# A change to a kernel

A Trainium2 kernel in raw Bass. Each change is traced through the code before it is run; then its result is given, and at the end why.

## The inputs

From the reference program:

~~~python
kernel_name = 'mk_dlrm_tower_d1_rec_r8_f5af3c'
~~~

The reference program's inputs, by name, type and shape:

~~~text
dense_ctx: float32 [2048, 16]
ids: int32 [2048, 27]
tbl_0: float32 [1000, 128]
tbl_1: float32 [1250, 128]
tbl_2: float32 [1000, 128]
tbl_3: float32 [1000, 128]
tbl_4: float32 [1250, 128]
tbl_5: float32 [1250, 128]
tbl_6: float32 [125000, 128]
tbl_7: float32 [12500, 128]
tbl_8: float32 [1250, 128]
tbl_9: float32 [12500, 128]
tbl_10: float32 [1250, 128]
tbl_11: float32 [1250, 128]
tbl_12: float32 [1250, 128]
tbl_13: float32 [1250, 128]
tbl_14: float32 [1250, 128]
tbl_15: float32 [12500, 128]
tbl_16: float32 [1000, 128]
tbl_17: float32 [12500, 128]
tbl_18: float32 [1000, 128]
tbl_19: float32 [12500, 128]
tbl_20: float32 [1000, 128]
tbl_21: float32 [1250, 128]
tbl_22: float32 [12500, 128]
tbl_23: float32 [1000, 128]
tbl_24: float32 [1000, 128]
tbl_25: float32 [1000, 128]
tbl_26: float32 [1000, 128]
W_top1: float32 [367, 512]
b_top1: float32 [512]
W_top2: float32 [512, 256]
b_top2: float32 [256]
W_top3: float32 [256, 1]
~~~

## The kernel

This version passes the check below. Parts that the changes do not touch are left out, as marked.

~~~python
from contextlib import ExitStack
import numpy as np
import concourse.bass as bass
from concourse import mybir
F32 = mybir.dt.float32
F32R = mybir.dt.float32r
I32 = mybir.dt.int32
ALU = mybir.AluOpType
ACT = mybir.ActivationFunctionType
P = 128
B, NF, D, CTX = 2048, 27, 128, 16
H1, H2 = 512, 256
TILES = 2
PAIRS = B // (TILES * P)
W = TILES * P
SIZES = [1000, 1250, 1000, 1000, 1250, 1250, 125000, 12500, 1250, 12500, 1250, 1250, 1250, 1250,
         1250, 12500, 1000, 12500, 1000, 12500, 1000, 1250, 12500, 1000, 1000, 1000, 1000]
MM_ROWS, CH = 1000, 8
MP = MM_ROWS // CH
NM = 10
MM_TABLES = [f for f in range(NF) if SIZES[f] == MM_ROWS][:NM]
XR, XCH, XHALVES = 1250, 10, 2
XH = XCH // XHALVES
X = SIZES.index(XR)
IDS_TABLES = MM_TABLES + [X]
GATHERED = [f for f in range(NF) if f not in IDS_TABLES]
NG = len(GATHERED)
SLOTS = GATHERED + IDS_TABLES
PARTS = 2
OH = 4
EMB_STAGES = 6
NE = NM + XHALVES
ACT_ONEHOTS = (3, 6)
LOOK_TABLES = 2
LOOK = NM // LOOK_TABLES
TR = [range(0, 4), range(4, 8), range(8, 12), range(12, 16)]
NT = len(TR)
BUILT = NM - len(ACT_ONEHOTS)
XJOB = LOOK
JOBS = LOOK + 1 + TILES * NT
EMB_BANKS = 4
BANK = [k % EMB_BANKS for k in range(JOBS)]
BY_DVE = (LOOK + 1) * [0] + TILES * [0, 1, 0, 1]
DVE_JOBS = sum(BY_DVE)
ACT_JOBS = JOBS - DVE_JOBS
IDS = [range(0, 2), range(2, OH), range(OH, NM + 1)]
CALLS_AFTER = [{3: 6}, {3: 8}]
def ids_part(k):
    return sum(k >= part.stop for part in IDS)
def row_job(t, k):
    return LOOK + 1 + t * NT + k
NJ = NF - 1
Q, G = 4, 32
SHIFTS, RUN = NF // 2, 9
PAIRS_CH = SHIFTS * RUN
KCH = NF // RUN
CTX_CH = [P - PAIRS_CH, CTX - (P - PAIRS_CH), 0]
K1 = [PAIRS_CH + n for n in CTX_CH]
JEXT = NF + SHIFTS
SLOT = NF
COLS = 32
MLP_JOBS = 6
BANKS = 2
N1, N2 = H1 // P, H2 // P
LAST_LAYERS = [("z", 0), ("h1", 0), ("h2", 0), ("z", 1), ("y", 0), ("h1", 1), ("h2", 1), ("y", 1)]
def first_layer_rows():
    rows = []
    for c in range(KCH):
# ... lines 69 to 75 left out
def dlrm_tower(nc, ids, ids_mm, ident_in, dense_ctx, tables, W1, b1, W2, b2, W3, out):
    with ExitStack() as ctx:
        def sb(name, shape, dt):
            return ctx.enter_context(nc.sbuf_tensor(name, shape, dt))
        def ps(name, shape):
            return ctx.enter_context(nc.psum_tensor(name, shape, F32))
        def sem(name):
            return ctx.enter_context(nc.semaphore(name))
        def sb_view(tile, first, dims, start=0, count=P):
            full = tile[:]
            pitch = full.ap[0][0]
            return bass.AP(full.tensor, start * pitch + first, [[pitch, count], *dims])
        ident = sb("ident", [P, P], F32)
        row_of = sb("row_of", [P, CH + XCH], F32)
        row_of_i = sb("row_of_i", [P, CH + XCH], I32)
        w1_sb = sb("w1_sb", [P, KCH, H1], F32)
        w2_sb = sb("w2_sb", [P, N1, H2], F32)
        w3_sb = sb("w3_sb", [P, N2], F32)
        b1_sb = sb("b1_sb", [P, N1], F32)
        b2_sb = sb("b2_sb", [P, N2], F32)
# ... lines 96 to 100 left out
        ids_b = sb("ids_b", [P, NM + 1, W], I32)
        onehot = sb("onehot", [P, OH, CH, W], F32R)
# ... lines 103 to 105 left out
        zT = sb("zT", [P, KCH, W], F32)
        h1 = sb("h1", [P, N1, W], F32)
        h2 = sb("h2", [P, N2, W], F32)
        y = sb("y", [1, W], F32)
        y_last = sb("y_last", [1, W], F32)
        stage = [sb_view(embT, t * (P * SLOT + COLS - NF) + k * CH * D, [[1, CH * D]])
                 for t in range(TILES) for k in range(EMB_STAGES // TILES)] + [
            turned[:, 0:CH * D], sb_view(h1, 0, [[1, CH * D]]),
            sb_view(w1_sb, 0, [[1, CH * D]]), sb_view(w2_sb, 0, [[1, CH * D]])]
        x_stage = turned[:, 0:XCH * D]
        emb_ps = [ps(f"emb_ps{k}", [P, 512]) for k in range(EMB_BANKS)]
        gram_ps = ps("gram_ps", [P, G * COLS])
        mlp_ps = [ps(f"mlp_ps{k}", [P, 512]) for k in range(2)]
# ... lines 119 to 129 left out
        s_row = sem("s_row")
        s_pad = sem("s_pad")
        s_idx = [sem(f"s_idx{t}") for t in range(TILES)]
        s_ids = [sem(f"s_ids{h}") for h in range(len(IDS))]
        s_ctx = sem("s_ctx")
        s_rows = [[sem(f"s_rows{t}_{k}") for k in range(NT)] for t in range(TILES)]
        pool_waited = sem("pool_waited")
        gathers_written = sem("gathers_written")
        sp_waited = sem("sp_waited")
        s_onehot = sem("s_onehot")
        s_away = sem("s_away")
        onehot_act = sem("onehot_act")
        s_looked = sem("s_looked")
        emb_filled = sem("emb_filled")
        emb_act = sem("emb_act")
        emb_dve = sem("emb_dve")
        gram_filled = sem("gram_filled")
        s_turned = sem("s_turned")
        s_ext = sem("s_ext")
        s_z = sem("s_z")
        mlp_filled = sem("mlp_filled")
        mlp_moved = sem("mlp_moved")
        s_out = sem("s_out")
        def past(eng, s, value):
            if not (isinstance(value, int) and value <= 0):
                eng.wait_ge(s, value)
        def sweep(eng, body):
            body(0, True, False)
            with eng.Fori(1, PAIRS - 1) as p:
                body(p, False, False)
            body(PAIRS - 1, False, True)
        def wait_moved(eng, p, job):
            by_dve = sum(BY_DVE[:job + 1])
            if BY_DVE[job]:
                eng.wait_ge(emb_dve, p * DVE_JOBS + by_dve)
            else:
                eng.wait_ge(emb_act, p * ACT_JOBS + job + 1 - by_dve)
        def looked(p, k):
            if isinstance(p, int) and p == 0:
                return k + 1
            return p * (LOOK + 1) + k
        def slot_free(eng, p, e):
            if e % LOOK_TABLES:
                eng.wait_ge(emb_filled, p * JOBS + e // LOOK_TABLES + 1)
            else:
                eng.wait_ge(s_looked, looked(p, e // LOOK_TABLES))
# ... lines 176 to 187 left out
        def load_in_two(eng, dst, src, landed):
            n = src.shape[0]
            for a, b in ((0, n // 16 * 16), (n // 16 * 16, n)):
                if a < b:
                    eng.dma_start(dst[a:b, :], src[a:b, :]).then_inc(landed, 16)
        block = ctx.enter_context(nc.Block())
        @block.sync
        def _(sp):
            def load_ids(p, h):
                a, b = IDS[h].start, IDS[h].stop
                src = ids_mm[bass.ds(p, 1), a * W:b * W].rearrange("one n -> (one n)")
                sp.dma_start(ids_b[:, a:b, :].rearrange("p f w -> p (f w)"), src.partition_broadcast(P)
                             ).then_inc(s_ids[h], 16)
            def ids_read(p, h):
                if isinstance(p, int) and p == 0:
                    done = IDS[h].stop if h < 2 else NM
                    sp.wait_ge(onehot_act, sum(f < done for f in ACT_ONEHOTS))
                    sp.wait_ge(s_onehot, done - sum(f < done for f in ACT_ONEHOTS))
                else:
                    sp.wait_ge(s_onehot, BUILT + (p - 1) * NE + (IDS[h].stop if h < 2 else NE))
            def load_idx(p, t):
                sp.dma_start(idx[:, t, :], ids[bass.ts(p * TILES + t, P), :]).then_inc(s_idx[t], 16)
            def load_table(k):
                src = tables[MM_TABLES[k]].rearrange("(p c) d -> p (c d)", c=CH)
                load_in_two(sp, stage[k], src, s_stage[k])
            def store_y(p, y):
                sp.dma_start(out[bass.ts(p, W), :].rearrange("n o -> o n"), y[:]).then_inc(s_out, 16)
            sp.sem_inc(s_out, 16)
            load_idx(0, 0)
# ... lines 217 to 242 left out
            def body(p, first, last):
                if not last and not first:
                    for h in range(2):
                        ids_read(p, h)
                        load_ids(p + 1, h)
                if first:
                    sp.wait_ge(s_pad, 1)
                past(sp, mlp_filled, (p - 1) * MLP_JOBS + TILES)
                src = dense_ctx[bass.ts(p, W), :].rearrange("(t p) c -> p t c", p=P)
                for c in range(KCH):
                    if CTX_CH[c]:
                        at = sum(CTX_CH[:c])
                        sp.dma_start(z[:, :, c, PAIRS_CH:PAIRS_CH + CTX_CH[c]], src[:, :, at:at + CTX_CH[c]]
                                     ).then_inc(s_ctx, 16)
                if not last:
                    for t in range(TILES):
                        for k in range(NT):
                            sp.wait_ge(s_rows[t][k], (p + 1) * 16 * len(TR[k]))
                            sp.sem_inc(sp_waited, 1)
                        if first:
                            sp.wait_ge(s_x, 16 * TILES)
                        load_idx(p + 1, t)
                        if t == 0:
                            ids_read(p, 2)
                            load_ids(p + 1, 2)
                if not first:
                    sp.wait_ge(mlp_moved, BANKS + p * MLP_JOBS)
                    store_y(p - 1, y)
            sweep(sp, body)
            sp.wait_ge(mlp_moved, BANKS + (PAIRS - 1) * MLP_JOBS + len(LAST_LAYERS))
            store_y(PAIRS - 1, y_last)
            sp.wait_ge(s_out, (PAIRS + 1) * 16)
        @block.gpsimd
        def _(pool):
            pool.iota(row_of_i[:, 0:CH], [[1, CH]], base=0, channel_multiplier=CH).then_inc(s_rowi, 1)
            pool.iota(row_of_i[:, CH:], [[1, XCH]], base=0, channel_multiplier=XCH).then_inc(s_rowi, 1)
            def one_queued(n):
                past(pool, gathers_written, n - 1)
# ... lines 281 to 303 left out
            def body(p, first, last):
                extra = 0 if first else TILES
                for t in range(TILES):
                    pool.wait_ge(s_idx[t], (p + 1) * 16)
                    for k in range(NT):
                        past(pool, emb_filled, (p - 1) * JOBS + row_job(t, k) + 1)
                        pool.sem_inc(pool_waited, 1)
                        keep_step(p, t, k)
                        for n in TR[k]:
                            f = GATHERED[n]
                            one_queued((p * TILES + t) * NG + n + (TILES if first and t else extra))
                            pool.indirect_dma_start(rows[:, t, n, :], None, tables[f],
                                                    bass.IndirectOffsetOnAxis(idx[:, t, f:f + 1], 0),
                                                    engine_sem=gathers_written
                                                    ).then_inc(s_rows[t][k], 16)
                    if first and t == 0:
                        pool.wait_ge(s_idx[1], 16)
                        for t2 in range(TILES):
                            one_queued(NG + t2)
                            pool.indirect_dma_start(x_rows[:, t2, :], None, tables[X],
                                                    bass.IndirectOffsetOnAxis(idx[:, t2, X:X + 1], 0),
                                                    engine_sem=gathers_written
                                                    ).then_inc(s_x, 16)
            sweep(pool, body)
        @block.scalar
        def _(act):
            def split_high(k):
                act.wait_ge(s_stage[k], 32)
                nc.scalar.activation(parts[0:MP, k, 0, :], stage[k][0:MP, :], ACT.Copy).then_inc(s_high, 1)
            def split_x_high():
                act.wait_ge(s_x_stage, 32)
                nc.scalar.activation(x_parts[0:MP, 0, :], x_stage[0:MP, :], ACT.Copy).then_inc(s_x_high, 1)
            def make_onehot(f):
                act.wait_ge(s_row, 1)
                act.wait_ge(s_ids[ids_part(f)], 16)
                if f >= OH:
                    slot_free(act, 0, f - OH)
                for c in range(CH):
                    nc.scalar.activation(onehot[:, f % OH, c, :], ids_b[:, f, :], ACT.Abs,
                                         bias=row_of[:, c:c + 1], scale=-1.0).then_inc(s_away, 1)
                act.wait_ge(s_away, CH * (ACT_ONEHOTS.index(f) + 1))
                nc.scalar.activation(onehot[:, f % OH], onehot[:, f % OH].bitcast(F32), ACT.Relu,
                                     bias=1.0, scale=-1.0).then_inc(onehot_act, 1)
            def move_lookup(p, k):
                act.wait_ge(emb_filled, p * JOBS + k + 1)
                if isinstance(p, int) and p == 0 and k == 0:
                    act.wait_ge(s_low, EMB_STAGES)
                nc.scalar.activation(*lookup_views(k), ACT.Copy).then_inc(emb_act, 1)
            def move_x(p):
                act.wait_ge(emb_filled, p * JOBS + XJOB + 1)
                nc.scalar.activation(*x_views(), ACT.Copy).then_inc(emb_act, 1)
            def move_rows(p, t, k):
                act.wait_ge(emb_filled, p * JOBS + row_job(t, k) + 1)
                nc.scalar.activation(*row_views(t, k), ACT.Copy).then_inc(emb_act, 1)
            def move_z(p, t):
                act.wait_ge(mlp_filled, p * MLP_JOBS + t + 1)
                nc.scalar.activation(zT[:, :, t * P:(t + 1) * P],
                                     mlp_ps[t][:, 0:KCH * P].rearrange("k (c b) -> k c b", c=KCH),
                                     ACT.Copy).then_inc(mlp_moved, 1)
            def bias_relu(dst, bias, p, job, ns):
                act.wait_ge(mlp_filled, p * MLP_JOBS + job + 1)
                for m, n in enumerate(ns):
                    last = nc.scalar.activation(dst[:, n, :], mlp_ps[job % 2][:, m * W:(m + 1) * W], ACT.Relu,
                                                bias=bias[:, n:n + 1])
                last.then_inc(mlp_moved, 1)
            def move_y(p):
                act.wait_ge(mlp_filled, (p + 1) * MLP_JOBS)
                act.wait_ge(s_out, (p + 1) * 16)
                nc.scalar.activation(y[:], mlp_ps[1][0:1, 0:W], ACT.Copy).then_inc(mlp_moved, 1)
            def last_layers(kind, t):
                job = LAST_LAYERS.index((kind, t))
                act.wait_ge(mlp_filled, (PAIRS - 1) * MLP_JOBS + job + 1)
                src, cols = mlp_ps[job % 2], bass.ts(t, P)
                if kind == "z":
                    done = nc.scalar.activation(zT[:, :, cols], src[:, 0:KCH * P].rearrange("k (c b) -> k c b", c=KCH),
                                                ACT.Copy)
                elif kind == "y":
                    done = nc.scalar.activation(y_last[:, cols], src[0:1, 0:P], ACT.Copy)
                else:
                    dst, bias, count = (h1, b1_sb, N1) if kind == "h1" else (h2, b2_sb, N2)
                    for n in range(count):
                        done = nc.scalar.activation(dst[:, n, cols], src[:, bass.ts(n, P)], ACT.Relu,
                                                    bias=bias[:, n:n + 1])
                done.then_inc(mlp_moved, 1)
            def layers(p, step):
                if step == 0:
                    move_z(p, 1)
                elif step == 1:
                    act.wait_ge(s_const, 16 * 4)
                    bias_relu(h1, b1_sb, p, 2, (0, 1))
                elif step == 2:
                    bias_relu(h1, b1_sb, p, 3, (2, 3))
                elif step == 3:
                    bias_relu(h2, b2_sb, p, 4, (0, 1))
                else:
                    move_y(p)
            act.sem_inc(mlp_moved, BANKS)
            for k in range(NM):
                if k in ACT_ONEHOTS:
                    make_onehot(k)
                split_high(k)
                if k >= NM - 2:
                    move_lookup(0, k - NM + 2)
            def body(p, first, last):
                for k in range(2 if first else 0, LOOK):
                    move_lookup(p, k)
                    if not first and k == 0:
                        layers(p - 1, 0)
                    if not first and k == 2:
                        layers(p - 1, 1)
                move_x(p)
                for t in range(TILES):
                    for k in range(NT):
                        if not BY_DVE[row_job(t, k)]:
                            if last and t and k == NT - 2:
                                layers(p - 1, 3)
                                layers(p - 1, 4)
                                last_layers("z", 0)
                            move_rows(p, t, k)
                    if not first and not (last and t):
                        layers(p - 1, 2 + t)
                    if first and t == 0:
                        split_x_high()
                if not last:
                    if not first:
                        layers(p - 1, 4)
                    move_z(p, 0)
            sweep(act, body)
            for kind, t in LAST_LAYERS[1:]:
                last_layers(kind, t)
        @block.vector
        def _(dve):
            def split_low(k):
                dve.wait_ge(s_stage[k], 32)
                dve.wait_ge(s_high, k + 1)
                nc.vector.tensor_tensor(parts[0:MP, k, 1, :], stage[k][0:MP, :],
                                        parts[0:MP, k, 0, :].bitcast(F32), ALU.subtract).then_inc(s_low, 1)
            def split_x_low():
                dve.wait_ge(s_x_stage, 32)
                dve.wait_ge(s_x_high, 1)
                nc.vector.tensor_tensor(x_parts[0:MP, 1, :], x_stage[0:MP, :],
                                        x_parts[0:MP, 0, :].bitcast(F32), ALU.subtract).then_inc(s_x_low, 1)
            def make_onehot(k):
                dve.wait_ge(s_ids[ids_part(k)], 16)
                if k >= OH:
                    slot_free(dve, 0, k - OH)
                for c in range(CH):
                    last = nc.vector.tensor_scalar(onehot[:, k % OH, c, :], ids_b[:, k, :], row_of[:, c:c + 1], None,
                                                   ALU.is_equal)
                last.then_inc(s_onehot, 1)
            def make_two(p, k):
                dve.wait_ge(s_ids[ids_part(k)], (p + 1) * 16)
                if k >= OH:
                    slot_free(dve, p, k + 1 - OH)
                else:
                    held = NM if isinstance(p, int) and p == 1 else NE
                    slot_free(dve, p - 1, [e for e in range(held) if e % OH == k + 1][-1])
                for c in range(CH):
                    last = nc.vector.tensor_scalar(onehot[:, k % OH:k % OH + LOOK_TABLES, c, :],
                                                   ids_b[:, k:k + LOOK_TABLES, :], row_of[:, c:c + 1], None,
                                                   ALU.is_equal)
                last.then_inc(s_onehot, LOOK_TABLES)
            def make_half(p, h):
                slot_free(dve, p, NM + h - OH)
# ... lines 468 to 472 left out
            def move_rows(p, t, k):
                dve.wait_ge(emb_filled, p * JOBS + row_job(t, k) + 1)
                nc.vector.tensor_copy(*row_views(t, k)).then_inc(emb_dve, 1)
            def flip(p, t):
                dve.wait_ge(gram_filled, p * TILES + t + 1)
                past(dve, s_z, p * TILES + t)
                nc.vector.transpose(turned[:, 0:NJ * G], gram_ps[:].rearrange("p (g j) -> p j g", g=G)[:, 0:NJ, :]
                                    ).then_inc(s_turned, 1)
            def fill_z(p, t):
                dve.wait_ge(s_turned, p * TILES + t + 1)
                nc.vector.tensor_copy(turned[:, NF * 32:], turned[:, 0:SHIFTS * 32]).then_inc(s_ext, 1)
                nc.vector.tensor_copy(sb_view(turned, NJ * 32 + NJ - SHIFTS, [[1, SHIFTS]]),
                                      sb_view(turned, (NJ - SHIFTS) * 32 + NJ, [[32, SHIFTS]])
                                      ).then_inc(s_ext, 1)
                dve.wait_ge(s_ext, (p * TILES + t + 1) * 2)
                src = sb_view(turned, 32, [[33 * RUN, KCH], [32, SHIFTS], [33, RUN]])
                dst = z[:, t, :, 0:PAIRS_CH].rearrange("b c (s r) -> b c s r", r=RUN)
                nc.vector.tensor_copy(dst, src).then_inc(s_z, 1)
            dve.memset(z[:, :, 1:, PAIRS_CH:], 0.0).then_inc(s_pad, 1)
            dve.wait_ge(s_rowi, 2)
            nc.vector.tensor_copy(row_of[:], row_of_i[:]).then_inc(s_row, 1)
            dve.memset(embT[:, :, P * SLOT:], 0.0).then_inc(s_pad, 1)
            dve.wait_ge(s_row, 1)
            make_onehot(0)
            make_onehot(1)
            split_low(0)
            split_low(1)
            make_onehot(2)
            split_low(2)
            split_low(3)
            for k in range(OH, NM):
                if k not in ACT_ONEHOTS:
                    make_onehot(k)
                split_low(k)
            def body(p, first, last):
                if not first:
                    flip(p - 1, 1)
                    fill_z(p - 1, 1)
                    for k in range(OH, NM, LOOK_TABLES):
                        make_two(p, k)
                    for h in range(XHALVES):
                        make_half(p, h)
                if not last and not first:
                    make_two(p + 1, 0)
                for t in range(TILES):
                    for k in range(NT):
                        if BY_DVE[row_job(t, k)]:
                            if last and t and k == 3:
                                fill_z(p, 0)
                            move_rows(p, t, k)
                    if t and not last:
                        fill_z(p, 0)
                    if first and t == 0:
                        split_x_low()
                        dve.wait_ge(s_x_low, 1)
                    if first and t:
                        make_two(p + 1, 0)
                    if not last and not first and t == 0:
                        make_two(p + 1, LOOK_TABLES)
                    if t == 0:
                        flip(p, 0)
                if first:
                    make_two(p + 1, LOOK_TABLES)
            sweep(dve, body)
            flip(PAIRS - 1, 1)
            fill_z(PAIRS - 1, 1)
        @block.tensor
        def _(pe):
            def bank_free(p, job):
                before = [j for j in range(job) if BANK[j] == BANK[job]]
                if before and not before[-1] < row_job(1, 0) <= job:
                    wait_moved(pe, p, before[-1])
            def lookup(p, k):
                bank_free(p, k)
                for m in range(LOOK_TABLES):
                    f = k * LOOK_TABLES + m
                    if isinstance(p, int) and p == 0:
                        pe.wait_ge(s_high, f + 1)
                        if f in ACT_ONEHOTS:
                            pe.wait_ge(onehot_act, ACT_ONEHOTS.index(f) + 1)
                        else:
                            pe.wait_ge(s_onehot, sum(k not in ACT_ONEHOTS for k in range(f + 1)))
                    elif m == 0:
                        pe.wait_ge(s_onehot, BUILT + (p - 1) * NE + f + LOOK_TABLES)
                    for part in range(PARTS):
                        if part and isinstance(p, int) and p == 0:
                            pe.wait_ge(s_low, f + 1)
                        for c in range(CH):
                            last = nc.tensor.matmul(emb_ps[BANK[k]][:, m * W:(m + 1) * W],
# ... lines 562 to 564 left out
                                                    stop=(c == CH - 1 and part == PARTS - 1))
                    last.then_inc(emb_filled if m else s_looked, 1)
            def lookup_x(p):
                bank_free(p, XJOB)
                pe.wait_ge(s_x_low, 1)
                for h in range(XHALVES):
                    pe.wait_ge(s_onehot, BUILT + (p - 1) * NE + NM + h + 1)
                    for part in range(PARTS):
                        for c in range(XH):
                            at = (h * XH + c) * D
# ... lines 575 to 586 left out
            def transpose_rows(p, t, k):
                bank = emb_ps[BANK[row_job(t, k)]]
                bank_free(p, row_job(t, k))
                pe.wait_ge(s_rows[t][k], (p + 1) * 16 * len(TR[k]))
                for m, n in enumerate(TR[k]):
                    done = nc.tensor.transpose(bank[:, m * P:(m + 1) * P], rows[:, t, n, :], ident[:])
                done.then_inc(emb_filled, 1)
            def gram(p, t, gs=range(G)):
                if 0 in gs:
                    emb_moved(p, t)
                    past(pe, s_turned, p * TILES + t)
                for g in gs:
                    for q in range(Q):
                        at = (g * Q + q) * SLOT
                        last = nc.tensor.matmul(gram_ps[q * COLS:(q + 1) * COLS, g * COLS:g * COLS + NJ],
                                                embT[:, t, at:at + COLS], embT[:, t, at:at + NJ],
                                                start=True, stop=True)
                if G - 1 in gs:
                    last.then_inc(gram_filled, 1)
            def transpose_z(p, t):
                pe.wait_ge(s_z, p * TILES + t + 1)
                pe.wait_ge(s_ctx, (p + 1) * 16 * sum(n > 0 for n in CTX_CH))
                pe.wait_ge(mlp_moved, p * MLP_JOBS + t + 1)
                for c in range(KCH):
                    last = nc.tensor.transpose(mlp_ps[t][:, c * P:(c + 1) * P], z[:, t, c, :], ident[:])
                last.then_inc(mlp_filled, 1)
# ... lines 613 to 622 left out
            def first_layer_rest(p, call):
                first_layer(p, 1, call)
            def second_layer(p, call):
# ... lines 626 to 630 left out
                if call == N2 * N1 - 1:
                    done.then_inc(mlp_filled, 1)
            def third_layer(p):
                pe.wait_ge(mlp_moved, BANKS + p * MLP_JOBS + 5)
                for m in range(N2):
                    done = nc.tensor.matmul(mlp_ps[1][0:1, 0:W], w3_sb[:, m:m + 1], h2[:, m, :],
                                            start=(m == 0), stop=(m == N2 - 1))
                done.then_inc(mlp_filled, 1)
            def last_layers(kind, t, ns=range(N1)):
                job, cols = LAST_LAYERS.index((kind, t)), bass.ts(t, P)
                dst = mlp_ps[job % 2]
                source = {"h1": "z", "h2": "h1", "y": "h2"}.get(kind)
                before = max(job - BANKS, LAST_LAYERS.index((source, t)) if source else job - BANKS)
                pe.wait_ge(mlp_moved, BANKS + (PAIRS - 1) * MLP_JOBS + before + 1)
                if kind == "z":
                    pe.wait_ge(s_z, (PAIRS - 1) * TILES + t + 1)
                    if t == 0:
                        pe.wait_ge(s_ctx, PAIRS * 16 * sum(n > 0 for n in CTX_CH))
                    for c in range(KCH):
                        done = nc.tensor.transpose(dst[:, c * P:(c + 1) * P], z[:, t, c, :], ident[:])
                elif kind == "h1":
                    for n in ns:
                        for c in range(KCH):
                            done = nc.tensor.matmul(dst[:, bass.ts(n, P)], w1_sb[0:K1[c], c, n * P:(n + 1) * P],
                                                    zT[0:K1[c], c, cols], start=(c == 0), stop=(c == KCH - 1))
                elif kind == "h2":
                    for m in range(N2):
                        for n in range(N1):
                            done = nc.tensor.matmul(dst[:, bass.ts(m, P)], w2_sb[:, n, m * P:(m + 1) * P],
                                                    h1[:, n, cols], start=(n == 0), stop=(n == N1 - 1))
                else:
                    for m in range(N2):
                        done = nc.tensor.matmul(dst[0:1, 0:P], w3_sb[:, m:m + 1], h2[:, m, cols],
                                                start=(m == 0), stop=(m == N2 - 1))
                if kind != "h1" or N1 - 1 in ns:
                    done.then_inc(mlp_filled, 1)
            def emb_moved(p, t):
                done = [row_job(t, k) for k in range(NT)]
                wait_moved(pe, p, max(j for j in done if BY_DVE[j]))
                wait_moved(pe, p, max(j for j in done if not BY_DVE[j]))
            def lookups(p, first, last):
                for k in range(LOOK):
                    lookup(p, k)
                    if not first and k == 0:
                        transpose_z(p - 1, 1)
                    if not first and k == 2:
                        pe.wait_ge(s_w1, 16 * sum(1 + (n % 16 > 0) for n in K1))
                        pe.wait_ge(s_const, 16 * 4)
                        for call in range(2 * KCH):
                            first_layer(p - 1, 0, call)
                if first:
                    transpose_x()
                else:
                    lookup_x(p)
            def last_rows(p):
                transpose_rows(p, 1, 0)
                for call in range(N2 * N1):
                    second_layer(p - 1, call)
                transpose_rows(p, 1, 1)
                third_layer(p - 1)
                last_layers("z", 0)
                transpose_rows(p, 1, 2)
                transpose_rows(p, 1, 3)
                last_layers("h1", 0, range(0, N1 // 2))
                gram(p, 1, range(0, G // 2))
                last_layers("h1", 0, range(N1 // 2, N1))
                gram(p, 1, range(G // 2, G))
                last_layers("h2", 0)
            def body(p, first, last):
                lookups(p, first, last)
                if first:
                    pe.wait_ge(s_ident, 16)
                    pe.wait_ge(s_pad, 2)
                for t in range(TILES):
                    if last and t:
                        last_rows(p)
                    else:
                        calls = 0
                        for k in range(NT):
                            transpose_rows(p, t, k)
                            for _ in range(0 if first else CALLS_AFTER[t].get(k, 0)):
                                (first_layer_rest, second_layer)[t](p - 1, calls)
                                calls += 1
                        gram(p, t)
                if not first and not last:
                    third_layer(p - 1)
                if not last:
                    transpose_z(p, 0)
            sweep(pe, body)
            for kind, t in LAST_LAYERS[3:]:
                last_layers(kind, t)
def kernel(**inputs):
    import concourse.bacc as bacc
    from concourse.bass_utils import run_bass_kernel_spmd
    nc = bacc.Bacc("TRN2", target_bir_lowering=False, num_devices=1)
    arrays = {}
    def give(name, a):
        a = np.ascontiguousarray(a)
        arrays[name] = a
        return nc.dram_tensor(name, a.shape, mybir.dt.from_np(a.dtype), kind="ExternalInput").ap()
# ... lines 731 to 734 left out
    ident = give("in_ident", np.eye(P, dtype=np.float32))
# ... lines 736 to 739 left out
    out = nc.dram_tensor("out", (B, 1), F32, kind="ExternalOutput").ap()
# ... lines 741 to 744 left out
~~~

## The check

Each version is built for the chip and then run in the instruction-level simulator with its race detector on. The run must end, and the outputs must be finite and agree with the reference within bounds. A version can fail by a data race, a semaphore race, a deadlock, NaN or inf, wrong values, a read of memory that it has not written, or a refusal by the build. The simulator fills memory that was never written with NaN and refuses most reads of bytes that still belong to an earlier tile.

## Change 1, to the kernel above

~~~diff
--- before.py
+++ after.py
@@ -30,12 +30,10 @@
 OH = 4
 EMB_STAGES = 6
 NE = NM + XHALVES
-ACT_ONEHOTS = (3, 6)
 LOOK_TABLES = 2
 LOOK = NM // LOOK_TABLES
 TR = [range(0, 4), range(4, 8), range(8, 12), range(12, 16)]
 NT = len(TR)
-BUILT = NM - len(ACT_ONEHOTS)
 XJOB = LOOK
 JOBS = LOOK + 1 + TILES * NT
 EMB_BANKS = 4
@@ -61,8 +59,8 @@
 COLS = 32
 MLP_JOBS = 6
 BANKS = 2
+TAIL_MOVES = 5
 N1, N2 = H1 // P, H2 // P
-LAST_LAYERS = [("z", 0), ("h1", 0), ("h2", 0), ("z", 1), ("y", 0), ("h1", 1), ("h2", 1), ("y", 1)]
 def first_layer_rows():
     rows = []
     for c in range(KCH):
@@ -107,7 +105,6 @@
         h1 = sb("h1", [P, N1, W], F32)
         h2 = sb("h2", [P, N2, W], F32)
         y = sb("y", [1, W], F32)
-        y_last = sb("y_last", [1, W], F32)
         stage = [sb_view(embT, t * (P * SLOT + COLS - NF) + k * CH * D, [[1, CH * D]])
                  for t in range(TILES) for k in range(EMB_STAGES // TILES)] + [
             turned[:, 0:CH * D], sb_view(h1, 0, [[1, CH * D]]),
@@ -137,8 +134,6 @@
         gathers_written = sem("gathers_written")
         sp_waited = sem("sp_waited")
         s_onehot = sem("s_onehot")
-        s_away = sem("s_away")
-        onehot_act = sem("onehot_act")
         s_looked = sem("s_looked")
         emb_filled = sem("emb_filled")
         emb_act = sem("emb_act")
@@ -150,6 +145,9 @@
         mlp_filled = sem("mlp_filled")
         mlp_moved = sem("mlp_moved")
         s_out = sem("s_out")
+        tail_filled = sem("tail_filled")
+        tail_act = sem("tail_act")
+        tail_dve = sem("tail_dve")
         def past(eng, s, value):
             if not (isinstance(value, int) and value <= 0):
                 eng.wait_ge(s, value)
@@ -158,6 +156,10 @@
             with eng.Fori(1, PAIRS - 1) as p:
                 body(p, False, False)
             body(PAIRS - 1, False, True)
+        def sweep_alike(eng, body):
+            body(0, True)
+            with eng.Fori(1, PAIRS) as p:
+                body(p, False)
         def wait_moved(eng, p, job):
             by_dve = sum(BY_DVE[:job + 1])
             if BY_DVE[job]:
@@ -200,17 +202,15 @@
                              ).then_inc(s_ids[h], 16)
             def ids_read(p, h):
                 if isinstance(p, int) and p == 0:
-                    done = IDS[h].stop if h < 2 else NM
-                    sp.wait_ge(onehot_act, sum(f < done for f in ACT_ONEHOTS))
-                    sp.wait_ge(s_onehot, done - sum(f < done for f in ACT_ONEHOTS))
+                    sp.wait_ge(s_onehot, IDS[h].stop if h < 2 else NM)
                 else:
-                    sp.wait_ge(s_onehot, BUILT + (p - 1) * NE + (IDS[h].stop if h < 2 else NE))
+                    sp.wait_ge(s_onehot, NM + (p - 1) * NE + (IDS[h].stop if h < 2 else NE))
             def load_idx(p, t):
                 sp.dma_start(idx[:, t, :], ids[bass.ts(p * TILES + t, P), :]).then_inc(s_idx[t], 16)
             def load_table(k):
                 src = tables[MM_TABLES[k]].rearrange("(p c) d -> p (c d)", c=CH)
                 load_in_two(sp, stage[k], src, s_stage[k])
-            def store_y(p, y):
+            def store_y(p):
                 sp.dma_start(out[bass.ts(p, W), :].rearrange("n o -> o n"), y[:]).then_inc(s_out, 16)
             sp.sem_inc(s_out, 16)
             load_idx(0, 0)
@@ -267,10 +267,10 @@
                             load_ids(p + 1, 2)
                 if not first:
                     sp.wait_ge(mlp_moved, BANKS + p * MLP_JOBS)
-                    store_y(p - 1, y)
+                    store_y(p - 1)
             sweep(sp, body)
-            sp.wait_ge(mlp_moved, BANKS + (PAIRS - 1) * MLP_JOBS + len(LAST_LAYERS))
-            store_y(PAIRS - 1, y_last)
+            sp.wait_ge(tail_act, TAIL_MOVES)
+            store_y(PAIRS - 1)
             sp.wait_ge(s_out, (PAIRS + 1) * 16)
         @block.gpsimd
         def _(pool):
@@ -333,17 +333,6 @@
             def split_x_high():
                 act.wait_ge(s_x_stage, 32)
                 nc.scalar.activation(x_parts[0:MP, 0, :], x_stage[0:MP, :], ACT.Copy).then_inc(s_x_high, 1)
-            def make_onehot(f):
-                act.wait_ge(s_row, 1)
-                act.wait_ge(s_ids[ids_part(f)], 16)
-                if f >= OH:
-                    slot_free(act, 0, f - OH)
-                for c in range(CH):
-                    nc.scalar.activation(onehot[:, f % OH, c, :], ids_b[:, f, :], ACT.Abs,
-                                         bias=row_of[:, c:c + 1], scale=-1.0).then_inc(s_away, 1)
-                act.wait_ge(s_away, CH * (ACT_ONEHOTS.index(f) + 1))
-                nc.scalar.activation(onehot[:, f % OH], onehot[:, f % OH].bitcast(F32), ACT.Relu,
-                                     bias=1.0, scale=-1.0).then_inc(onehot_act, 1)
             def move_lookup(p, k):
                 act.wait_ge(emb_filled, p * JOBS + k + 1)
                 if isinstance(p, int) and p == 0 and k == 0:
@@ -370,21 +359,12 @@
                 act.wait_ge(mlp_filled, (p + 1) * MLP_JOBS)
                 act.wait_ge(s_out, (p + 1) * 16)
                 nc.scalar.activation(y[:], mlp_ps[1][0:1, 0:W], ACT.Copy).then_inc(mlp_moved, 1)
-            def last_layers(kind, t):
-                job = LAST_LAYERS.index((kind, t))
-                act.wait_ge(mlp_filled, (PAIRS - 1) * MLP_JOBS + job + 1)
-                src, cols = mlp_ps[job % 2], bass.ts(t, P)
-                if kind == "z":
-                    done = nc.scalar.activation(zT[:, :, cols], src[:, 0:KCH * P].rearrange("k (c b) -> k c b", c=KCH),
-                                                ACT.Copy)
-                elif kind == "y":
-                    done = nc.scalar.activation(y_last[:, cols], src[0:1, 0:P], ACT.Copy)
-                else:
-                    dst, bias, count = (h1, b1_sb, N1) if kind == "h1" else (h2, b2_sb, N2)
-                    for n in range(count):
-                        done = nc.scalar.activation(dst[:, n, cols], src[:, bass.ts(n, P)], ACT.Relu,
-                                                    bias=bias[:, n:n + 1])
-                done.then_inc(mlp_moved, 1)
+            def tail_relu(dst, bias, t, bank, ns, filled):
+                act.wait_ge(tail_filled, filled)
+                for n in ns:
+                    last = nc.scalar.activation(dst[:, n, t * P:(t + 1) * P], emb_ps[bank][:, n * P:(n + 1) * P],
+                                                ACT.Relu, bias=bias[:, n:n + 1])
+                last.then_inc(tail_act, 1)
             def layers(p, step):
                 if step == 0:
                     move_z(p, 1)
@@ -399,12 +379,10 @@
                     move_y(p)
             act.sem_inc(mlp_moved, BANKS)
             for k in range(NM):
-                if k in ACT_ONEHOTS:
-                    make_onehot(k)
                 split_high(k)
                 if k >= NM - 2:
                     move_lookup(0, k - NM + 2)
-            def body(p, first, last):
+            def body(p, first):
                 for k in range(2 if first else 0, LOOK):
                     move_lookup(p, k)
                     if not first and k == 0:
@@ -415,22 +393,23 @@
                 for t in range(TILES):
                     for k in range(NT):
                         if not BY_DVE[row_job(t, k)]:
-                            if last and t and k == NT - 2:
-                                layers(p - 1, 3)
-                                layers(p - 1, 4)
-                                last_layers("z", 0)
                             move_rows(p, t, k)
-                    if not first and not (last and t):
+                    if not first:
                         layers(p - 1, 2 + t)
                     if first and t == 0:
                         split_x_high()
-                if not last:
-                    if not first:
-                        layers(p - 1, 4)
-                    move_z(p, 0)
-            sweep(act, body)
-            for kind, t in LAST_LAYERS[1:]:
-                last_layers(kind, t)
+                if not first:
+                    layers(p - 1, 4)
+                move_z(p, 0)
+            sweep_alike(act, body)
+            tail_relu(h1, b1_sb, 0, 0, (0, 1), 1)
+            move_z(PAIRS - 1, 1)
+            tail_relu(h1, b1_sb, 1, 2, (0, 1), 3)
+            tail_relu(h2, b2_sb, 0, 0, range(N2), 5)
+            tail_relu(h2, b2_sb, 1, 1, (0,), 6)
+            act.wait_ge(tail_filled, 8)
+            act.wait_ge(s_out, PAIRS * 16)
+            nc.scalar.activation(y[:], mlp_ps[0][0:1, 0:W], ACT.Copy).then_inc(tail_act, 1)
         @block.vector
         def _(dve):
             def split_low(k):
@@ -443,19 +422,11 @@
                 dve.wait_ge(s_x_high, 1)
                 nc.vector.tensor_tensor(x_parts[0:MP, 1, :], x_stage[0:MP, :],
                                         x_parts[0:MP, 0, :].bitcast(F32), ALU.subtract).then_inc(s_x_low, 1)
-            def make_onehot(k):
-                dve.wait_ge(s_ids[ids_part(k)], 16)
-                if k >= OH:
-                    slot_free(dve, 0, k - OH)
-                for c in range(CH):
-                    last = nc.vector.tensor_scalar(onehot[:, k % OH, c, :], ids_b[:, k, :], row_of[:, c:c + 1], None,
-                                                   ALU.is_equal)
-                last.then_inc(s_onehot, 1)
             def make_two(p, k):
                 dve.wait_ge(s_ids[ids_part(k)], (p + 1) * 16)
                 if k >= OH:
                     slot_free(dve, p, k + 1 - OH)
-                else:
+                elif not (isinstance(p, int) and p == 0):
                     held = NM if isinstance(p, int) and p == 1 else NE
                     slot_free(dve, p - 1, [e for e in range(held) if e % OH == k + 1][-1])
                 for c in range(CH):
@@ -488,22 +459,30 @@
                 src = sb_view(turned, 32, [[33 * RUN, KCH], [32, SHIFTS], [33, RUN]])
                 dst = z[:, t, :, 0:PAIRS_CH].rearrange("b c (s r) -> b c s r", r=RUN)
                 nc.vector.tensor_copy(dst, src).then_inc(s_z, 1)
+            def tail_relu(dst, bias, t, bank, ns, filled):
+                dve.wait_ge(tail_filled, filled)
+                for n in ns:
+                    last = nc.vector.tensor_scalar(dst[:, n, t * P:(t + 1) * P], emb_ps[bank][:, n * P:(n + 1) * P],
+                                                   bias[:, n:n + 1], 0.0, ALU.add, ALU.max)
+                last.then_inc(tail_dve, 1)
             dve.memset(z[:, :, 1:, PAIRS_CH:], 0.0).then_inc(s_pad, 1)
             dve.wait_ge(s_rowi, 2)
             nc.vector.tensor_copy(row_of[:], row_of_i[:]).then_inc(s_row, 1)
             dve.memset(embT[:, :, P * SLOT:], 0.0).then_inc(s_pad, 1)
             dve.wait_ge(s_row, 1)
-            make_onehot(0)
-            make_onehot(1)
+            make_two(0, 0)
             split_low(0)
             split_low(1)
-            make_onehot(2)
+            make_two(0, 2)
             split_low(2)
+            make_two(0, 4)
             split_low(3)
-            for k in range(OH, NM):
-                if k not in ACT_ONEHOTS:
-                    make_onehot(k)
+            make_two(0, 6)
+            for k in range(4, 8):
                 split_low(k)
+            make_two(0, 8)
+            split_low(8)
+            split_low(9)
             def body(p, first, last):
                 if not first:
                     flip(p - 1, 1)
@@ -517,10 +496,8 @@
                 for t in range(TILES):
                     for k in range(NT):
                         if BY_DVE[row_job(t, k)]:
-                            if last and t and k == 3:
-                                fill_z(p, 0)
                             move_rows(p, t, k)
-                    if t and not last:
+                    if t:
                         fill_z(p, 0)
                     if first and t == 0:
                         split_x_low()
@@ -536,6 +513,9 @@
             sweep(dve, body)
             flip(PAIRS - 1, 1)
             fill_z(PAIRS - 1, 1)
+            tail_relu(h1, b1_sb, 0, 1, (2, 3), 2)
+            tail_relu(h1, b1_sb, 1, 3, (2, 3), 4)
+            tail_relu(h2, b2_sb, 1, 2, (1,), 7)
         @block.tensor
         def _(pe):
             def bank_free(p, job):
@@ -548,12 +528,10 @@
                     f = k * LOOK_TABLES + m
                     if isinstance(p, int) and p == 0:
                         pe.wait_ge(s_high, f + 1)
-                        if f in ACT_ONEHOTS:
-                            pe.wait_ge(onehot_act, ACT_ONEHOTS.index(f) + 1)
-                        else:
-                            pe.wait_ge(s_onehot, sum(k not in ACT_ONEHOTS for k in range(f + 1)))
+                        if m == 0:
+                            pe.wait_ge(s_onehot, f + LOOK_TABLES)
                     elif m == 0:
-                        pe.wait_ge(s_onehot, BUILT + (p - 1) * NE + f + LOOK_TABLES)
+                        pe.wait_ge(s_onehot, NM + (p - 1) * NE + f + LOOK_TABLES)
                     for part in range(PARTS):
                         if part and isinstance(p, int) and p == 0:
                             pe.wait_ge(s_low, f + 1)
@@ -568,7 +546,7 @@
                 bank_free(p, XJOB)
                 pe.wait_ge(s_x_low, 1)
                 for h in range(XHALVES):
-                    pe.wait_ge(s_onehot, BUILT + (p - 1) * NE + NM + h + 1)
+                    pe.wait_ge(s_onehot, NM + (p - 1) * NE + NM + h + 1)
                     for part in range(PARTS):
                         for c in range(XH):
                             at = (h * XH + c) * D
@@ -591,18 +569,16 @@
                 for m, n in enumerate(TR[k]):
                     done = nc.tensor.transpose(bank[:, m * P:(m + 1) * P], rows[:, t, n, :], ident[:])
                 done.then_inc(emb_filled, 1)
-            def gram(p, t, gs=range(G)):
-                if 0 in gs:
-                    emb_moved(p, t)
-                    past(pe, s_turned, p * TILES + t)
-                for g in gs:
+            def gram(p, t):
+                emb_moved(p, t)
+                past(pe, s_turned, p * TILES + t)
+                for g in range(G):
                     for q in range(Q):
                         at = (g * Q + q) * SLOT
                         last = nc.tensor.matmul(gram_ps[q * COLS:(q + 1) * COLS, g * COLS:g * COLS + NJ],
                                                 embT[:, t, at:at + COLS], embT[:, t, at:at + NJ],
                                                 start=True, stop=True)
-                if G - 1 in gs:
-                    last.then_inc(gram_filled, 1)
+                last.then_inc(gram_filled, 1)
             def transpose_z(p, t):
                 pe.wait_ge(s_z, p * TILES + t + 1)
                 pe.wait_ge(s_ctx, (p + 1) * 16 * sum(n > 0 for n in CTX_CH))
@@ -636,39 +612,11 @@
                     done = nc.tensor.matmul(mlp_ps[1][0:1, 0:W], w3_sb[:, m:m + 1], h2[:, m, :],
                                             start=(m == 0), stop=(m == N2 - 1))
                 done.then_inc(mlp_filled, 1)
-            def last_layers(kind, t, ns=range(N1)):
-                job, cols = LAST_LAYERS.index((kind, t)), bass.ts(t, P)
-                dst = mlp_ps[job % 2]
-                source = {"h1": "z", "h2": "h1", "y": "h2"}.get(kind)
-                before = max(job - BANKS, LAST_LAYERS.index((source, t)) if source else job - BANKS)
-                pe.wait_ge(mlp_moved, BANKS + (PAIRS - 1) * MLP_JOBS + before + 1)
-                if kind == "z":
-                    pe.wait_ge(s_z, (PAIRS - 1) * TILES + t + 1)
-                    if t == 0:
-                        pe.wait_ge(s_ctx, PAIRS * 16 * sum(n > 0 for n in CTX_CH))
-                    for c in range(KCH):
-                        done = nc.tensor.transpose(dst[:, c * P:(c + 1) * P], z[:, t, c, :], ident[:])
-                elif kind == "h1":
-                    for n in ns:
-                        for c in range(KCH):
-                            done = nc.tensor.matmul(dst[:, bass.ts(n, P)], w1_sb[0:K1[c], c, n * P:(n + 1) * P],
-                                                    zT[0:K1[c], c, cols], start=(c == 0), stop=(c == KCH - 1))
-                elif kind == "h2":
-                    for m in range(N2):
-                        for n in range(N1):
-                            done = nc.tensor.matmul(dst[:, bass.ts(m, P)], w2_sb[:, n, m * P:(m + 1) * P],
-                                                    h1[:, n, cols], start=(n == 0), stop=(n == N1 - 1))
-                else:
-                    for m in range(N2):
-                        done = nc.tensor.matmul(dst[0:1, 0:P], w3_sb[:, m:m + 1], h2[:, m, cols],
-                                                start=(m == 0), stop=(m == N2 - 1))
-                if kind != "h1" or N1 - 1 in ns:
-                    done.then_inc(mlp_filled, 1)
             def emb_moved(p, t):
                 done = [row_job(t, k) for k in range(NT)]
                 wait_moved(pe, p, max(j for j in done if BY_DVE[j]))
                 wait_moved(pe, p, max(j for j in done if not BY_DVE[j]))
-            def lookups(p, first, last):
+            def lookups(p, first):
                 for k in range(LOOK):
                     lookup(p, k)
                     if not first and k == 0:
@@ -682,43 +630,54 @@
                     transpose_x()
                 else:
                     lookup_x(p)
-            def last_rows(p):
-                transpose_rows(p, 1, 0)
-                for call in range(N2 * N1):
-                    second_layer(p - 1, call)
-                transpose_rows(p, 1, 1)
-                third_layer(p - 1)
-                last_layers("z", 0)
-                transpose_rows(p, 1, 2)
-                transpose_rows(p, 1, 3)
-                last_layers("h1", 0, range(0, N1 // 2))
-                gram(p, 1, range(0, G // 2))
-                last_layers("h1", 0, range(N1 // 2, N1))
-                gram(p, 1, range(G // 2, G))
-                last_layers("h2", 0)
-            def body(p, first, last):
-                lookups(p, first, last)
+            def body(p, first):
+                lookups(p, first)
                 if first:
                     pe.wait_ge(s_ident, 16)
                     pe.wait_ge(s_pad, 2)
                 for t in range(TILES):
-                    if last and t:
-                        last_rows(p)
-                    else:
-                        calls = 0
-                        for k in range(NT):
-                            transpose_rows(p, t, k)
-                            for _ in range(0 if first else CALLS_AFTER[t].get(k, 0)):
-                                (first_layer_rest, second_layer)[t](p - 1, calls)
-                                calls += 1
-                        gram(p, t)
-                if not first and not last:
+                    calls = 0
+                    for k in range(NT):
+                        transpose_rows(p, t, k)
+                        for _ in range(0 if first else CALLS_AFTER[t].get(k, 0)):
+                            (first_layer_rest, second_layer)[t](p - 1, calls)
+                            calls += 1
+                    gram(p, t)
+                if not first:
                     third_layer(p - 1)
-                if not last:
-                    transpose_z(p, 0)
-            sweep(pe, body)
-            for kind, t in LAST_LAYERS[3:]:
-                last_layers(kind, t)
+                transpose_z(p, 0)
+            def tail_first_layer(t, banks):
+                pe.wait_ge(mlp_moved, BANKS + (PAIRS - 1) * MLP_JOBS + t + 1)
+                for n in range(N1):
+                    for c in range(KCH):
+                        done = nc.tensor.matmul(emb_ps[banks[n]][:, n * P:(n + 1) * P],
+                                                w1_sb[0:K1[c], c, n * P:(n + 1) * P],
+                                                zT[0:K1[c], c, t * P:(t + 1) * P], start=(c == 0), stop=(c == KCH - 1))
+                    if n == N1 - 1 or banks[n] != banks[n + 1]:
+                        done.then_inc(tail_filled, 1)
+            def tail_second_layer(t, banks):
+                pe.wait_ge(tail_act, t + 1)
+                pe.wait_ge(tail_dve, t + 1)
+                for m in range(N2):
+                    for n in range(N1):
+                        done = nc.tensor.matmul(emb_ps[banks[m]][:, m * P:(m + 1) * P], w2_sb[:, n, m * P:(m + 1) * P],
+                                                h1[:, n, t * P:(t + 1) * P], start=(n == 0), stop=(n == N1 - 1))
+                    if m == N2 - 1 or banks[m] != banks[m + 1]:
+                        done.then_inc(tail_filled, 1)
+            def tail_third_layer():
+                pe.wait_ge(tail_act, TAIL_MOVES - 1)
+                pe.wait_ge(tail_dve, TILES + 1)
+                for m in range(N2):
+                    done = nc.tensor.matmul(mlp_ps[0][0:1, 0:W], w3_sb[:, m:m + 1], h2[:, m, :],
+                                            start=(m == 0), stop=(m == N2 - 1))
+                done.then_inc(tail_filled, 1)
+            sweep_alike(pe, body)
+            tail_first_layer(0, [0, 0, 1, 1])
+            transpose_z(PAIRS - 1, 1)
+            tail_first_layer(1, [2, 2, 3, 3])
+            tail_second_layer(0, [0, 0])
+            tail_second_layer(1, [1, 2])
+            tail_third_layer()
 def kernel(**inputs):
     import concourse.bacc as bacc
     from concourse.bass_utils import run_bass_kernel_spmd
~~~

### Trace

1. Hunks in order.
 - Constants: `ACT_ONEHOTS`, `BUILT`, `LAST_LAYERS` go; `TAIL_MOVES = 5` arrives.
 - Buffers: `y_last` goes.
 - Semaphores: `s_away` and `onehot_act` go; `tail_filled`, `tail_act`, `tail_dve` arrive. `sweep_alike` is added.
 - SP: `ids_read` counts from NM; the last store uses `y` and waits on `tail_act`.
 - ACT: `make_onehot` and `last_layers` go; `tail_relu` arrives; the body runs alike for p = 1..7, then a tail.
 - DVE: `make_two` takes p = 0; the setup is reordered; `fill_z(p, 0)` always follows t = 1; three tail ReLUs.
 - PE: first-pair waits change, `s_onehot` is rebased, `gram` is whole, and the tail uses `emb_ps[0..3]` and `mlp_ps`.

2. Constants: PAIRS = 8, LOOK = 5, JOBS = 14, `row_job(1,0)` = 10, DVE_JOBS = 4, ACT_JOBS = 10, NE = 12. IDS are 0..1, 2..3, 4..10. No printed line still uses a deleted name. The unprinted lines are unchanged by the diff.

3. Can the DVE setup stall? `make_two(0,0)` has no slot wait and raises `s_onehot` to 2. `split_low(0)` and `split_low(1)` give `s_low` 2. `make_two(0,2)` gives 4, then `split_low(2)` runs. `make_two(0,4)` calls `slot_free(dve, 0, 1)`, so `emb_filled >= 1`. `lookup(0,0)` needs `s_high` 2, `s_onehot` 2 and `s_low` 2, all raised earlier. `split_low(3)` comes next. `make_two(0,6)` waits for `emb_filled >= 2`; `lookup(0,1)` needs `s_onehot` 4 and `s_low` 4, both there. `split_low(4..7)` follows. `make_two(0,8)` waits for 3; `lookup(0,2)` needs 6 and 6, both there. `lookup(0,4)` shares bank 0 with job 0 and needs `emb_act` 1. ACT's `move_lookup(0,0)` needs `s_low >= 6`, available. No cycle.

4. Are the one-hot slots safe? Tables 4,5 overwrite slots 0,1 after `emb_filled` 1, when tables 0,1 were multiplied. Tables 6,7 overwrite slots 2,3 after 2; tables 8,9 overwrite slots 0,1 after 3. Each wait covers both readers, since `emb_filled` rises on the m = 1 table. PE waits `s_onehot >= f + LOOK_TABLES`, raised by two on the last of eight `tensor_scalar` instructions.

5. Is the rebased count right? Pair 0 leaves 10. `make_two(1,0)` gives 12 and `lookup(1,0)` waits 10+0+0+2 = 12. Table 8 of pair 1 gives 20, which its lookup awaits. `lookup_x` awaits 21 and 22, assuming `make_half` (partly left out) adds one each; the old base made the same assumption. Pair 2 starts at 22: 10+12+2 = 24 matches. `make_two(1,0)` frees table 9 with `emb_filled >= 5`, and `make_two(1,2)` frees table 7 with 4.

6. Are `ids_b` reloads ordered? For pair 0, `ids_read` waits 2, 4 or 10; all readers are now DVE, in that order. For p >= 1 the bound is 10+(p-1)*12 plus 2, 4 or 12. The DVE reads have finished at those values. The removed ACT waits on `s_row` and `s_ids` protected only `make_onehot`, which is gone. The unprinted setup order of SP matters for `s_ids[2]`, now needed before `split_low(3)`. No printed line puts that load behind `s_low` 4, and no verdict can rest on it.

7. Last pair in the common body, p = 7. PE runs the pair-6 layers, then `third_layer(6)` waits `mlp_moved >= 2+36+5 = 43`. ACT reaches 43 with `layers(6,3)`, after the t = 1 rows. `layers(6,4)` makes 44 and `move_z(7,0)` makes 45. SP's `store_y(6)` waits 44. `transpose_z(7,0)` waits `s_z` 15, from `fill_z(7,0)` after DVE's row moves; those need only transposes that PE has issued earlier. `gram(7,1)` needs `s_turned` 15, given by `flip(7,0)`. DVE then runs `flip(7,1)` with `gram_filled` 16 and `s_z` 15, both reachable.

8. Tail filling counts. `tail_first_layer(0,[0,0,1,1])` increments at n = 1 and n = 3: 1, 2. `tail_first_layer(1,[2,2,3,3])` gives 3, 4. `tail_second_layer(0,[0,0])` gives 5; `[1,2]` gives 6, 7; the third layer gives 8. ACT awaits 1, 3, 5, 6, 8 and DVE awaits 2, 4, 7. These match banks 0, 2, 0, 1, mlp_ps[0] and 1, 3, 2. Columns match too: DVE's n = 2,3 read 256:512 of bank 1, and its last ReLU reads 128:256 of bank 2, where m = 1 was written.

9. Are the four `emb_ps` banks free at the tail? Jobs 10..13 use banks 2, 3, 0, 1. `gram(7,1)` calls `emb_moved`, which waits for job 13 on DVE and job 12 on ACT, so all earlier moves by each engine are done.

10. PSUM collisions inside the tail. The Trainium skill's PSUM page makes two engines in one bank and quadrant at once an error. Bank 0 is rewritten after `tail_act` 1, its reader's count. Bank 1 is rewritten after `tail_dve` 1, carried by the wait for `tail_dve >= 2`. Bank 2 is rewritten after `tail_act` 2. PE writing bank 2 at m = 1 while ACT reads bank 1 touches different banks. `mlp_ps[0]` was last read by `move_z(7,0)`, awaited at 45. `mlp_ps[1]` takes `transpose_z(7,1)` after `mlp_moved >= 44`, which includes `move_y(6)`. No overlap.

11. Accumulation groups: could a `start=True` in a shared bank destroy n = 0? Each group finishes with `stop` before the next begins, and `first_mm` clears bits, not data. The finished sums survive.

12. SBUF operands. `zT` t = 1 is written by `move_z(7,1)` after `mlp_filled` 44 and read at `mlp_moved` 46. `h1` t = 0 is read after `tail_act` 1 and `tail_dve` 1; t = 1 after 2 and 2. Old readers of `h1`, `h2` (the pair-6 layers) precede the `tail_filled` increments on PE, whose matmuls complete in order. Cross-engine rewriting of `h1` by DVE after ACT's pair-6 write is ordered through PE's `mlp_moved` waits. `h2` is complete at `tail_act` 4 and `tail_dve` 3, exactly the third layer's waits.

13. Does DVE read biases without waiting on `s_const`? PE waits `s_const, 16 * 4` in `lookups` before any `tail_filled`; DVE waits on that semaphore, so the chain reaches the loads. The new `tensor_scalar` reads one fp32 PSUM tensor plus a [P,1] SBUF scalar and writes SBUF; the Trainium skill's VectorE page allows such a scalar.

14. Tail deadlock and `y`. ACT: count 1, then `move_z(7,1)`, which needs `transpose_z(7,1)`, issued before PE needs 46. No cycle. ACT overwrites `y` after `s_out >= 128` = 16 + 7 stores. SP waits `tail_act` 5, the fifth ACT increment, then `s_out` 144 = 9*16.

15. The forecast is a pass. The riskiest new access is PE's rewriting of `emb_ps[1]` and `emb_ps[2]` in the second layer; `pe.wait_ge(tail_act, t + 1)` and `pe.wait_ge(tail_dve, t + 1)` close it. What remains uncertain is the unprinted SP setup.

Verdict before the run: it passes the check (chance of passing: 93 in 100).

### Result

The version passed the check. It also gave the right result on a Trainium2 chip.

## Why change 1 passed

A near version failed with a data race:

~~~text
PsumBankConflict: PSUM bank conflict (core 0): Activation READ(emb_ps0) and the earlier PE WRITE(emb_ps0) both use PSUM bank 0, partitions 0-31, and nothing orders them: the earlier instruction is PE instruction #3937 and engine Activation is only synchronized with PE instructions through #3931.
Prior Instruction I-2563 :  PE Matmult out=[dt.float32@emb_ps0_set+384:[[512, 128], [1, 128]]] in=[dt.float32@zT_set+512:[[768, 117], [1, 128]], dt.float32@w1_sb_set+1408:[[1536, 117], [1, 128]]] start_tensor_calc=False stop_tensor_calc=True tile_size=(128, 128) tile_position=(0, 0)  update:S[tail_filled]++1
[cut]
~~~

From that version to this one (the hunks that bear on the fault; one other is left out):

~~~diff
--- before.py
+++ after.py
@@ -405,8 +405,8 @@
             tail_relu(h1, b1_sb, 0, 0, (0, 1), 1)
             move_z(PAIRS - 1, 1)
-            tail_relu(h1, b1_sb, 1, 1, (0, 1), 3)
-            tail_relu(h2, b2_sb, 0, 2, (0,), 5)
-            tail_relu(h2, b2_sb, 1, 3, (0,), 7)
-            act.wait_ge(tail_filled, 9)
+            tail_relu(h1, b1_sb, 1, 2, (0, 1), 3)
+            tail_relu(h2, b2_sb, 0, 0, range(N2), 5)
+            tail_relu(h2, b2_sb, 1, 1, (0,), 6)
+            act.wait_ge(tail_filled, 8)
             act.wait_ge(s_out, PAIRS * 16)
             nc.scalar.activation(y[:], mlp_ps[0][0:1, 0:W], ACT.Copy).then_inc(tail_act, 1)
@@ -514,8 +514,7 @@
             flip(PAIRS - 1, 1)
             fill_z(PAIRS - 1, 1)
-            tail_relu(h1, b1_sb, 0, 0, (2, 3), 2)
-            tail_relu(h1, b1_sb, 1, 1, (2, 3), 4)
-            tail_relu(h2, b2_sb, 0, 2, (1,), 6)
-            tail_relu(h2, b2_sb, 1, 3, (1,), 8)
+            tail_relu(h1, b1_sb, 0, 1, (2, 3), 2)
+            tail_relu(h1, b1_sb, 1, 3, (2, 3), 4)
+            tail_relu(h2, b2_sb, 1, 2, (1,), 7)
         @block.tensor
         def _(pe):
@@ -648,25 +647,25 @@
                     third_layer(p - 1)
                 transpose_z(p, 0)
-            def tail_first_layer(t):
+            def tail_first_layer(t, banks):
                 pe.wait_ge(mlp_moved, BANKS + (PAIRS - 1) * MLP_JOBS + t + 1)
                 for n in range(N1):
                     for c in range(KCH):
-                        done = nc.tensor.matmul(emb_ps[t][:, n * P:(n + 1) * P],
+                        done = nc.tensor.matmul(emb_ps[banks[n]][:, n * P:(n + 1) * P],
                                                 w1_sb[0:K1[c], c, n * P:(n + 1) * P],
                                                 zT[0:K1[c], c, t * P:(t + 1) * P], start=(c == 0), stop=(c == KCH - 1))
-                    if n % 2:
+                    if n == N1 - 1 or banks[n] != banks[n + 1]:
                         done.then_inc(tail_filled, 1)
-            def tail_second_layer(t):
+            def tail_second_layer(t, banks):
                 pe.wait_ge(tail_act, t + 1)
                 pe.wait_ge(tail_dve, t + 1)
                 for m in range(N2):
                     for n in range(N1):
-                        done = nc.tensor.matmul(emb_ps[TILES + t][:, m * P:(m + 1) * P],
-                                                w2_sb[:, n, m * P:(m + 1) * P], h1[:, n, t * P:(t + 1) * P],
-                                                start=(n == 0), stop=(n == N1 - 1))
-                    done.then_inc(tail_filled, 1)
+                        done = nc.tensor.matmul(emb_ps[banks[m]][:, m * P:(m + 1) * P], w2_sb[:, n, m * P:(m + 1) * P],
+                                                h1[:, n, t * P:(t + 1) * P], start=(n == 0), stop=(n == N1 - 1))
+                    if m == N2 - 1 or banks[m] != banks[m + 1]:
+                        done.then_inc(tail_filled, 1)
             def tail_third_layer():
-                pe.wait_ge(tail_act, 2 * TILES)
-                pe.wait_ge(tail_dve, 2 * TILES)
+                pe.wait_ge(tail_act, TAIL_MOVES - 1)
+                pe.wait_ge(tail_dve, TILES + 1)
                 for m in range(N2):
                     done = nc.tensor.matmul(mlp_ps[0][0:1, 0:W], w3_sb[:, m:m + 1], h2[:, m, :],
@@ -674,9 +673,9 @@
                 done.then_inc(tail_filled, 1)
             sweep_alike(pe, body)
-            tail_first_layer(0)
+            tail_first_layer(0, [0, 0, 1, 1])
             transpose_z(PAIRS - 1, 1)
-            tail_first_layer(1)
-            for t in range(TILES):
-                tail_second_layer(t)
+            tail_first_layer(1, [2, 2, 3, 3])
+            tail_second_layer(0, [0, 0])
+            tail_second_layer(1, [1, 2])
             tail_third_layer()
 def kernel(**inputs):
~~~

The easiest break was in the tail's first layer. PE signals a finished half, ACT starts reading it, and PE carries on writing. `tail_first_layer(0, [0, 0, 1, 1])` with `emb_ps[banks[n]]` moves PE to bank 1 when `tail_filled` reaches 1. The increment comes only where `banks[n] != banks[n + 1]` or at the last n. The two readers are split the same way: ACT takes bank 0 with `(0, 1), 1` and DVE takes bank 1 with `(2, 3), 2`.

The near version wrote all four n into `emb_ps[t]` and incremented at `if n % 2`. ACT's wait for 1 covered only n = 0 and 1, while n = 2 and 3 were still being written to bank 0. The message fits. The write at `emb_ps0_set+384` is n = 3, and w1 offset 1408 = 2*512 + 384 is c = 2. PE #3937 is six matmuls after #3931, which is two n times three c. Disjoint columns do not help: the message and the Trainium skill's PSUM page both make two engines in one bank and quadrant a conflict.

For reuse in the second layer, `pe.wait_ge(tail_act, t + 1)` and `pe.wait_ge(tail_dve, t + 1)` cover the readers of banks 0, 1 and 2.

The trace in hindsight. The forecast was right. Steps 8 and 10 decided it: step 8 pairs each `tail_filled` value with its bank and reader, and step 10 orders the bank reuse. Step 10 applies the signal-then-keep-writing test only to the second layer ("PE writing bank 2 at m = 1 while ACT reads bank 1"). It never says this for bank 0 against bank 1, or bank 2 against bank 3, in the first layer, which is where the near version failed; step 15 also names the reuse as the riskiest access. Step 5 assumed one increment per `make_half`, and step 6 left SP's setup order open. The passing run shows no stall or wrong count from either.

To carry over. When a PE layer signals parts of its output to ACT or DVE before it has finished, check that every PE write after the increment goes to a different PSUM bank (or at least a different quadrant) from the one the woken engine reads, until PE has waited for that read to finish; disjoint columns of one bank and quadrant are not enough.
